# A change to a kernel

A Trainium2 kernel in raw Bass. Each change is traced through the code before it is run; then its result is given, and at the end why.

## The inputs

From the reference program:

~~~python
kernel_name = 'mk_vit_tower_cls_d2_tok_img256_r4_427aee'
~~~

The reference program's inputs, by name, type and shape:

~~~text
x: float32 [4, 3, 64, 64]
cls_tok: float32 [1, 1, 64]
L0_tok_ln1_g: float32 [192]
L0_tok_ln1_b: float32 [192]
L0_tok_W1: float32 [192, 64]
L0_tok_b1: float32 [64]
L0_tok_ln2_g: float32 [64]
L0_tok_ln2_b: float32 [64]
L0_tok_Wp1: float32 [64, 64]
L0_tok_bp1: float32 [64]
L0_tok_lnp_g: float32 [64]
L0_tok_lnp_b: float32 [64]
L0_tok_Wp2: float32 [64, 64]
L0_tok_bp2: float32 [64]
L0_attn_log_lambda_real: float32 [64]
L0_attn_lambda_imag: float32 [64]
L0_attn_log_dt: float32 [64]
L0_attn_B: float32 [64, 64]
L0_attn_C_real: float32 [64, 64]
L0_attn_C_imag: float32 [64, 64]
L0_ffn_Wq_pk: float32 [64, 512]
L0_ffn_pk_keys: float32 [2, 64, 8, 32]
L0_ffn_Wq: float32 [64, 512]
L0_ffn_keys_table: float32 [32768, 64]
L0_ffn_values_table: float32 [32768, 64]
L0_ffn_Wo: float32 [512, 64]
L1_attn_W1: float32 [64, 64]
L1_attn_W2: float32 [64, 64]
L1_attn_bias: float32 [64]
L1_attn_memory_weights: float32 [41, 64]
L1_ffn_Wr: float32 [64, 8]
L1_ffn_br: float32 [8]
L1_ffn_W1: float32 [8, 64, 64]
L1_ffn_b1: float32 [8, 64]
L1_ffn_g1: float32 [8, 64]
L1_ffn_be1: float32 [8, 64]
L1_ffn_m1: float32 [8, 64]
L1_ffn_v1: float32 [8, 64]
L1_ffn_W2: float32 [8, 64, 64]
L1_ffn_b2: float32 [8, 64]
L1_ffn_g2: float32 [8, 64]
L1_ffn_be2: float32 [8, 64]
L1_ffn_m2: float32 [8, 64]
L1_ffn_v2: float32 [8, 64]
L1_ffn_Wo: float32 [8, 64, 64]
L1_ffn_bo: float32 [8, 64]
~~~

## The kernel

This version passes the check below. Parts that the changes do not touch are left out, as marked.

~~~python
from collections import namedtuple
from contextlib import ExitStack
import concourse.bass as bass
from concourse import mybir
ALU = mybir.AluOpType
ACT = mybir.ActivationFunctionType
AX = mybir.AxisListType.X
F32 = mybir.dt.float32
BF16 = mybir.dt.bfloat16
NB = 4
D = 64
SEG = 64
REP = 3
T = 1 + REP * SEG
TOK = NB * SEG
FLAT = NB * (T - 1) + 1
CLS = FLAT - 1
TIMED = NB * T
HALF_F = [(0, 2 * (T - 1)), (2 * (T - 1), FLAT)]
HALF_T = [(0, 2 * T), (2 * T, TIMED)]
PATCH = 192
PC = PATCH // 2
EPS = 1e-5
TOP_LINKS = 13
BN_EPS = 1e-3
H = 8
NK = 64
TOPK = 16
DK = 32
GUARD = 60.0
SLACK = float(2 ** -22)
NEG = -3.0e38
STAIR = [TOPK // (a + 1) for a in range(TOPK)]
NCAND = sum(STAIR)
WIDE = FLAT + FLAT % 2
WH = WIDE // 2
TILE = 128
NTILE = (FLAT - 1) // TILE
JH = 32
CH = 16
GRP = 4
NTG = 2 * CH // GRP
ND, NE, NW = 4, 2, 4
TAPS = 40
PAIRS = (TAPS + 2) // 2
E_ = 8
EP = E_ // 2
C64 = dict(tok_b1=0, ln2_g=1, ln2_b=2, bp1=3, lnp_g=4, lnp_b=5, bp2=6, cls=7, l1_bias=8, m0=9,
           Wp1=10, Wp2=74, BT2=138, W1=266, W2=330, Wr=394, end=402)
C128 = dict(lr=0, li=1, ldt=2, CriT=3, CirT=67, end=131)
CC = dict(ident=0, m0=TILE, m1=2 * TILE, end=2 * TILE + T)
MOE_P = 10
SEMS = """
# ... lines 54 to 56 left out
ssm_exp ssm_n2 ssm_rn ssm_r2 ssm_r ssm_r0 ssm_rinv ssm_ri2 ssm_phase ssm_wc ssm_bx ssm_g ssm_q ssm_q2 ssm_y res_flat
pk_m pk_mc identb_ready sel_ready xst_ready sim_done sims_ready cut_e cut_es s0p_ready zinv_ready
s1h s1r s1m s1p_ready s0q_ready settled tr0_done tr0_read trz_done trz_read tr1_done tr1_read even_ready
b_ready d_ready e_ready w_ready w_used acc_read
tab0 tab1 tab2 tab3 tab4 tab5 tab6 tab7
timed_ready wst_ready kvh_ready q_done q_ready qk_done sc_ready nm_ready p_exp rec_ready p_ready pt_done pt_ready
vw_done vw_ready pv_done res_att
fir_w fir_pad fir_in fir_tot fir_tb fir_tbs fir_done res_fir
bn_sd bn_rec bn_ready
moe_feat moe_log moe_nm moe_le moe_gate moe_gt moe_gts moe_gb moe_gbs moe_h1 moe_a1 moe_h2 moe_a2 moe_w2g moe_y out_ready
out_done
""".split()
Semaphores = namedtuple("Semaphores", SEMS)
LN_SEMS = ("mean", "xc", "sq", "var", "std", "out")
LnSemaphores = namedtuple("LnSemaphores", LN_SEMS)
def tower(nc, xT, tokp, p64, p128, const, sel, pkw, table, wqo, fir, moe, moe_w, out):
    with ExitStack() as ctx:
        def sb(name, shape, dt=F32):
            return ctx.enter_context(nc.sbuf_tensor(name, shape, dt))
        ps = ctx.enter_context(nc.psum_tensor("ps", [128, 8, 512], F32))
        s = Semaphores(*[ctx.enter_context(nc.semaphore(n)) for n in SEMS])
        LN_BASE = dict(ln2=0, lnp=1, lns=2, lnf=3, lna=5, lnm=7)
        ln = LnSemaphores(*[ctx.enter_context(nc.semaphore("ln_" + n)) for n in LN_SEMS])
        kv = sb("kv", [128, H, WIDE])
        zbc = sb("zbc", [128, H, WIDE])
# ... lines 82 to 114 left out
        def col(name, n=1):
            return p64_sb[:, C64[name]:C64[name] + n]
        def par(name, n=1):
            return p128_sb[:, C128[name]:C128[name] + n]
        ident = const_sb[:, CC["ident"]:CC["ident"] + 128]
        mask0 = const_sb[:, CC["m0"]:CC["m0"] + TILE]
        mask1 = const_sb[0:T - TILE, CC["m1"]:CC["m1"] + T]
# ... lines 122 to 155 left out
        d_sb, e_sb, w_sb = ring[:, 0:ND], ring[:, ND:ND + NE], ring[:, ND + NE:ND + NE + NW]
        tab_in = [s.tab0, s.tab1, s.tab2, s.tab3, s.tab4, s.tab5, s.tab6, s.tab7]
        x2t = sb("x2t", [D, TIMED])
        rest = sb("rest", [D, TIMED])
        wqo_sb = sb("wqo_sb", [128, H, D])
        wst = sb("wst", [128, D])
        kvh = sb("kvh", [128, NB, T])
        q_sb = sb("q_sb", [D, NB, T])
        a0 = sb("a0", [TILE, NB, TILE])
        a1 = sb("a1", [T - TILE, NB, T])
        amax = sb("amax", [TILE, 2, NB])
        asum = sb("asum", [TILE, 2, NB])
        arec = sb("arec", [TILE, 2, NB])
        pt0 = sb("pt0", [TILE, NB, TILE])
        pt1 = sb("pt1", [TILE, NB, T - TILE])
        pt2 = sb("pt2", [T - TILE, NB, T - TILE])
        vw0 = sb("vw0", [TILE, NB, D])
        vw1 = sb("vw1", [T - TILE, NB, D])
        def settle(eng):
            eng.sem_inc(s.settled, 1)
# ... lines 176 to 193 left out
        def link(ins):
            nlink[0] += 1
            ins.then_inc(s.dve_chain, 1)
            dve.wait_ge(s.dve_chain, nlink[0])
        def ln_pe(k, src, ready, need, parts, banks):
            for i, (a, b) in enumerate(parts):
                pe.wait_ge(ready, need[i])
                nc.tensor.matmul(ps[0:D, banks[0] + i, 0:b - a], ones64[:], src[:, a:b],
                                 start=True, stop=True).then_inc(ln.mean, 1)
            for i, (a, b) in enumerate(parts):
                pe.wait_ge(ln.sq, LN_BASE[k] + i + 1)
                nc.tensor.matmul(ps[0:D, banks[1] + i, 0:b - a], ones64[:], lnw[:, 1, a:b],
                                 start=True, stop=True).then_inc(ln.var, 1)
        def ln_act(k, parts, banks):
            for i, (a, b) in enumerate(parts):
                act.wait_ge(ln.xc, LN_BASE[k] + i + 1)
                nc.scalar.activation(lnw[:, 1, a:b], lnw[:, 0, a:b], ACT.Square).then_inc(ln.sq, 1)
            for i, (a, b) in enumerate(parts):
                act.wait_ge(ln.var, LN_BASE[k] + i + 1)
                nc.scalar.activation(lnw[:, 2, a:b], ps[0:D, banks[1] + i, 0:b - a], ACT.Sqrt,
                                     bias=eps_sb[0:D, 0:1]).then_inc(ln.std, 1)
        def ln_dve(k, src, dst, parts, banks, affine=None):
            for i, (a, b) in enumerate(parts):
                dve.wait_ge(ln.mean, LN_BASE[k] + i + 1)
                nc.vector.tensor_tensor(lnw[:, 0, a:b], src[:, a:b], ps[0:D, banks[0] + i, 0:b - a],
                                        ALU.subtract).then_inc(ln.xc, 1)
            for i, (a, b) in enumerate(parts):
                dve.wait_ge(ln.std, LN_BASE[k] + i + 1)
                link(nc.vector.reciprocal(lnw[:, 2, a:b], lnw[:, 2, a:b]))
                last = nc.vector.tensor_tensor(dst[:, a:b], lnw[:, 0, a:b], lnw[:, 2, a:b], ALU.mult)
                if affine:
                    link(last)
                    last = nc.vector.tensor_scalar(dst[:, a:b], dst[:, a:b], affine[0], affine[1],
                                                   ALU.mult, ALU.add)
                last.then_inc(ln.out, 1)
# ... lines 229 to 252 left out
        def _(pool):
            n = [0]
            def pl(ins):
                n[0] += 1
                ins.then_inc(s.pool_chain, 1)
                pool.wait_ge(s.pool_chain, n[0])
# ... lines 259 to 264 left out
            def c(k):
                return sp_[:, k:k + 1]
            tt, ts, stt = nc.gpsimd.tensor_tensor, nc.gpsimd.tensor_scalar, nc.gpsimd.scalar_tensor_tensor
            pool.wait_ge(s.in_p128, 16)
            pool.wait_ge(s.ssm_exp, 2)
            pl(ts(c(DT), c(DT), 0.005, 0.1, ALU.max, ALU.min))
            pl(tt(c(AR), c(DT), c(EL), ALU.mult))
# ... lines 272 to 277 left out
            pl(tt(c(N2), c(OM), c(OM), ALU.mult))
            tt(c(N2), c(N2), c(AI2), ALU.add).then_inc(s.ssm_n2, 1)
            pl(tt(c(T1), c(AR2), c(AI2), ALU.add))
            pl(ts(c(T1), c(T1), -1.0, 1.0, ALU.mult, ALU.add))
            pl(tt(c(BRE), c(DT), c(OM), ALU.mult))
            pl(tt(c(BIM), c(DT), c(AI), ALU.mult))
            pool.wait_ge(s.ssm_rn, 1)
            pl(tt(c(ARE), c(T1), c(RN), ALU.mult))
            pl(tt(c(AIM), c(AI), c(RN), ALU.mult))
# ... lines 287 to 290 left out
            pl(tt(c(T1), c(AIM), c(AIM), ALU.mult))
            tt(c(R2), c(R2), c(T1), ALU.add).then_inc(s.ssm_r2, 1)
            pool.wait_ge(s.ssm_rinv, 1)
            pl(tt(c(T1), c(R2), c(RI), ALU.mult))
            pl(tt(c(R), c(R), c(T1), ALU.add))
            ts(c(R), c(R), 0.5, None, ALU.mult).then_inc(s.ssm_r, 1)
            pool.wait_ge(s.ssm_ri2, 1)
            pl(nc.gpsimd.memset(ph[:, 0, 0:1], 1.0))
            pl(nc.gpsimd.memset(ph[:, 1, 0:1], 0.0))
# ... lines 300 to 313 left out
            for lo, a, b, neg in ((0, BRE, BIM, False), (D, BIM, BRE, True)):
# ... lines 315 to 317 left out
                last = tt(pin[q, :], pin[q, :], pin2[q, :], ALU.subtract if neg else ALU.add)
                pl(last) if lo == 0 else last.then_inc(s.ssm_phase, 1)
            pool.wait_ge(s.ssm_phase, 1)
            pl(ts(wcs[0:D, 0, :], p128_sb[0:D, C128["CriT"]:C128["CriT"] + D], 1.0, None, ALU.mult))
            pl(ts(wcs[D:128, 0, :], p128_sb[D:128, C128["CriT"]:C128["CriT"] + D], -1.0, None, ALU.mult))
            ts(wcs[:, 1, :], par("CirT", D), -1.0, None, ALU.mult).then_inc(s.ssm_wc, 1)
            pool.wait_ge(s.ssm_g, NB)
            nc.gpsimd.memset(vq[:, 1, CLS:CLS + 1], 0.0)
            tt(vq[:, 1, 0:CLS].rearrange("p (b t) -> p b t", b=NB), g_sb[:, :, 1:T],
               ph[:, 1, 1:T].unsqueeze(1).broadcast_to([128, NB, T - 1]), ALU.mult).then_inc(s.ssm_q2, 1)
            nc.gpsimd.memset(s0t[:, :, FLAT:WIDE], -1.0)
            nc.gpsimd.memset(s1t[:, :, FLAT:WIDE], 0.0).then_inc(s.even_ready, 1)
            def pieces(u, n, rows):
                pool.wait_ge(s.s1h, n + 1)
                pool.wait_ge(s.s1p_ready, n + 1)
                tt(s1r[0:rows], sim[0:rows, u, H:2 * H].rearrange("p h (j k) -> p (h j) k", j=2),
                   s1p[0:rows, u, :, 0], ALU.subtract).then_inc(s.s1r, 1)
                pool.wait_ge(s.s1m, n + 1)
                tt(s1p[0:rows, u, :, 2], s1r[0:rows], s1p[0:rows, u, :, 1], ALU.subtract).then_inc(s.s1p_ready, 1)
                pool.wait_ge(s.s0p_ready, n + 1)
                tt(s0p[0:rows, u, :, 1], sim[0:rows, u, 0:H], cut[0:rows, 2].unsqueeze(2).broadcast_to([rows, H, NK]),
                   ALU.subtract).then_inc(s.s0q_ready, 1)
            pool.sem_inc(s.s1p_ready, 1)
            with pool.Fori(0, NTILE // 2) as i:
                for u in range(2):
                    pieces(u, 2 * i + u, TILE)
            pieces(0, NTILE, 1)
            pool.wait_ge(s.bn_rec, 1)
            prm = moe_sb[:].rearrange("p a (l k) -> p a l k", l=2)
            pl(tt(bn[:, 0], prm[:, :, :, 1], bn[:, 0], ALU.mult))
            pl(tt(bn[:, 2], prm[:, :, :, 0], prm[:, :, :, 3], ALU.subtract))
            pl(tt(bn[:, 2], bn[:, 2], bn[:, 0], ALU.mult))
            tt(bn[:, 1], bn[:, 2], prm[:, :, :, 2], ALU.add).then_inc(s.bn_ready, 1)
            pool.wait_ge(s.in_fir, 16)
            pool.wait_ge(s.w_used, NW + H * 2 * CH)
            nc.gpsimd.memset(xpad[:, :, 0:TAPS + 1], 0.0)
            pl(ts(firm, fir_sb[:, 0:PAIRS], fir_sb[:, PAIRS:PAIRS + 1], None, ALU.subtract))
# ... lines 355 to 359 left out
        def _(act_):
# ... lines 361 to 365 left out
            act.wait_ge(s.in_p128, 16)
            nc.scalar.activation(sp_[:, 0:1], par("lr"), ACT.Exp).then_inc(s.ssm_exp, 1)
            nc.scalar.activation(sp_[:, 1:2], par("ldt"), ACT.Exp).then_inc(s.ssm_exp, 1)
            act.wait_ge(s.tok_var, 1)
            nc.scalar.activation(tk[:, 2, 0], ps[0:PC, 1, 0:TOK], ACT.Sqrt, bias=eps_sb[0:PC, 0:1]).then_inc(s.tok_std, 1)
            act.wait_ge(s.in_p64, 16)
            act.wait_ge(s.tok_z, 1)
            nc.scalar.activation(tz[:, 0], ps[0:D, 2, 0:TOK], ACT.Identity, bias=col("tok_b1")).then_inc(s.tok_zb, 1)
            nc.scalar.copy(u_sb[:, TOK:TOK + 1], col("cls")).then_inc(s.cls_ready, 1)
            act.wait_ge(s.ssm_r2, 1)
            nc.scalar.activation(sp_[:, 13:14], sp_[:, 12:13], ACT.Sqrt).then_inc(s.ssm_r0, 1)
# ... lines 377 to 380 left out
            act.wait_ge(ln.out, LN_BASE["lnp"] + 1)
            nc.scalar.activation(tz[:, 4], tz[:, 3], ACT.Exp, scale=-1.0).then_inc(s.silu_e, 1)
            act.wait_ge(s.tok_o, 1)
            nc.scalar.activation(u_sb[:, 0:TOK], ps[0:D, 0, 0:TOK], ACT.Identity, bias=col("bp2")).then_inc(s.tok_ready, 1)
            ln_act("lns", [(0, TOK + 1)], (1, 2))
            act.wait_ge(s.in_sel, 16)
            nc.scalar.copy(sel_sb[:], sel_in).then_inc(s.sel_ready, 1)
            act.wait_ge(s.in_moe, 16)
            nc.scalar.activation(bn[:, 3], moe_sb[:].rearrange("p a (l k) -> p a l k", l=2)[:, :, :, 4], ACT.Sqrt,
                                 bias=eps_sb[:, 1:2]).then_inc(s.bn_sd, 1)
            act.wait_ge(s.in_const, 16)
            nc.scalar.copy(identb[:], ident).then_inc(s.identb_ready, 1)
            mv = m_sb[:].rearrange("p (g q k) -> p g q k", g=4, q=4)
            for q in range(4):
# ... lines 395 to 397 left out
            ln_act("lnf", HALF_F, (3, 5))
            def stage_tile(u, lo, rows):
                nc.scalar.copy(xst[:, u, 0:rows], x2[:, lo]).then_inc(s.xst_ready, 1)
            def scores_out(u, n, rows):
                act.wait_ge(s.sim_done, n + 1)
                for k in range(2):
                    nc.scalar.copy(sim[0:rows, u, 8 * k:8 * k + 8], ps[0:rows, k, :].rearrange("p (h k) -> p h k", k=NK)
                                   ).then_inc(s.sims_ready, 1)
                act.wait_ge(s.sims_ready, 2 * n + 2)
                nc.scalar.copy(s1p[0:rows, u, :, 0], sim[0:rows, u, H:2 * H].rearrange("p h (j k) -> p (h j) k", j=2)
                               ).then_inc(s.s1h, 1)
                act.wait_ge(s.s1r, n + 1)
                nc.scalar.copy(s1p[0:rows, u, :, 1], s1r[0:rows]).then_inc(s.s1m, 1)
            def turned_out(n, lo, rows):
                act.wait_ge(s.cut_e, n + 1)
                nc.scalar.activation(ez[0:rows, 1], ez[0:rows, 0], ACT.Exp).then_inc(s.cut_es, 1)
                act.wait_ge(s.tr0_done, n + 1)
                nc.scalar.copy(s0t[:, :, lo], ps[:, 2:4, :].rearrange("p a (h k) -> p (a h) k", h=4)[:, :, 0:rows]
                               ).then_inc(s.tr0_read, 1)
                act.wait_ge(s.tr1_done, n + 1)
                nc.scalar.copy(s1t[:, :, lo], ps[0:3 * JH, 6:8, :].bitcast(BF16).rearrange("p a (h k) -> p (a h) k", h=8)[:, :, 0:rows]
                               ).then_inc(s.tr1_read, 1)
                act.wait_ge(s.trz_done, n + 1)
                nc.scalar.copy(zbc[:, :, lo], ps[:, 4:6, :].rearrange("p a (h k) -> p (a h) k", h=4)[:, :, 0:rows]
                               ).then_inc(s.trz_read, 1)
            act.wait_ge(ln.out, LN_BASE["lnf"] + 2)
            stage_tile(0, slice(0, TILE), TILE)
# ... lines 425 to 433 left out
            scores_out(1, n + 1, TILE)
            turned_out(n, slice(n * TILE, n * TILE + TILE), TILE)
            stage_tile(0, slice(CLS, FLAT), 1)
            scores_out(0, NTILE, 1)
            turned_out(n + 1, slice(n * TILE + TILE, CLS), TILE)
            turned_out(NTILE, slice(CLS, FLAT), 1)
            with act.Fori(0, H) as h:
                for c in range(2 * CH):
                    act.wait_ge(s.d_ready, h * 2 * CH + c + 1)
                    nc.scalar.activation(e_sb[:, c % NE], d_sb[:, c % ND], ACT.Exp).then_inc(s.e_ready, 1)
                act.wait_ge(s.w_used, NW + (h + 1) * 2 * CH)
                nc.scalar.copy(kv[:, bass.ds(h, 1), :].rearrange("p o (a n) -> p (o a) n", a=2),
                               ps[:, 4:6, 0:WH]).then_inc(s.acc_read, 1)
            act.wait_ge(s.in_wqo, 16)
            act.sem_inc(s.vw_done, 1)
            with act.Fori(0, H) as h:
                act.wait_ge(s.vw_done, h + 1)
                nc.scalar.copy(wst[:].unsqueeze(1), wqo_sb[:, bass.ds(h, 1), :]).then_inc(s.wst_ready, 1)
                act.wait_ge(s.q_done, h + 1)
                nc.scalar.mul(q_sb[:].rearrange("p b t -> p (b t)").rearrange("p (a n) -> p a n", a=2),
                              ps[0:D, 0:2, 0:2 * T], float(D) ** -0.5).then_inc(s.q_ready, 1)
                act.wait_ge(s.nm_ready, h + 1)
                for b in range(NB):
                    nc.scalar.activation(a0[:, b], a0[:, b], ACT.Exp, bias=amax[:, 0, b:b + 1],
                                         accum_out=asum[:, 0, b:b + 1])
                    last = nc.scalar.activation(a1[:, b], a1[:, b], ACT.Exp, bias=amax[0:T - TILE, 1, b:b + 1],
                                                accum_out=asum[0:T - TILE, 1, b:b + 1])
                last.then_inc(s.p_exp, 1)
                act.wait_ge(s.pt_done, h + 1)
                nc.scalar.copy(pt0[:], ps[:, 5, :].rearrange("p (b i) -> p b i", b=NB))
                nc.scalar.copy(pt1[:], ps[:, 6, 0:NB * (T - TILE)].rearrange("p (b i) -> p b i", b=NB))
                nc.scalar.copy(pt2[:], ps[0:T - TILE, 7, 0:NB * (T - TILE)].rearrange("p (b i) -> p b i", b=NB)
                               ).then_inc(s.pt_ready, 1)
            ln_act("lna", HALF_T, (2, 4))
            act.wait_ge(s.fir_w, 1)
            for a in range(2):
                act.wait_ge(ln.out, LN_BASE["lna"] + a + 1)
                nc.scalar.copy(xpad[0:D, 2 * a:2 * a + 2, TAPS:TAPS + T],
                               xl[:, 2 * a * T:(2 * a + 2) * T].rearrange("p (b t) -> p b t", b=2)).then_inc(s.fir_in, 1)
            act.wait_ge(s.fir_tb, 1)
# ... lines 474 to 481 left out
            for p in range(EP):
# ... lines 483 to 489 left out
                if p == 0:
                    act.wait_ge(s.moe_gt, 1)
                    nc.scalar.copy(gt[:], ps[0:E_, 7, 0:T]).then_inc(s.moe_gts, 1)
                    act.wait_ge(s.moe_gb, 1)
                    nc.scalar.copy(gb.rearrange("p (c a) t -> p c (a t)", c=2), ps[:, 6:8, 0:2 * T]).then_inc(s.moe_gbs, 1)
        @block.vector
        def _(dve_):
# ... lines 497 to 507 left out
            for c in range(2):
                nc.vector.tensor_scalar(tk[:, 3, c], tk[:, 3, c], tokp_sb[:, c:c + 1], tokp_sb[:, 2 + c:3 + c],
                                        ALU.mult, ALU.add).then_inc(s.tok_xn, 1)
            dve.wait_ge(s.ssm_n2, 1)
            nc.vector.reciprocal(sp_[:, 8:9], sp_[:, 7:8]).then_inc(s.ssm_rn, 1)
            dve.wait_ge(s.in_p64, 16)
            ln_dve("ln2", tz[:, 0], tz[:, 1], [(0, TOK)], (3, 4), (col("ln2_g"), col("ln2_b")))
            dve.wait_ge(s.ssm_r0, 1)
            link(nc.vector.tensor_scalar(sp_[:, 20:21], sp_[:, 13:14], 1e-30, None, ALU.max))
            nc.vector.reciprocal(sp_[:, 14:15], sp_[:, 20:21]).then_inc(s.ssm_rinv, 1)
            ln_dve("lnp", tz[:, 2], tz[:, 3], [(0, TOK)], (6, 7), (col("lnp_g"), col("lnp_b")))
            dve.wait_ge(s.ssm_r, 1)
            link(nc.vector.tensor_scalar(sp_[:, 20:21], sp_[:, 13:14], 1e-30, None, ALU.max))
            nc.vector.reciprocal(sp_[:, 14:15], sp_[:, 20:21]).then_inc(s.ssm_ri2, 1)
            dve.wait_ge(s.silu_e, 1)
            link(nc.vector.tensor_scalar(tz[:, 4], tz[:, 4], 1.0, None, ALU.add))
# ... lines 524 to 564 left out
            def shaped(ap):
                return ap.rearrange("p (b t) -> p b t", b=NB)
# ... lines 567 to 571 left out
            def best_tile(u, n, rows):
                k = [0]
                sm, tp = sim[0:rows, u], top[0:rows]
                def lk(ins):
                    k[0] += 1
                    ins.then_inc(s.top_chain, 1)
                    dve.wait_ge(s.top_chain, n * TOP_LINKS + k[0])
                    settle(dve)
# ... lines 580 to 629 left out
                lk(nc.vector.reduce_sum(cut[0:rows, 0], ez[0:rows, 1], AX))
                nc.vector.reciprocal(zinv[0:rows, u], cut[0:rows, 0]).then_inc(s.zinv_ready, 1)
                assert k[0] == TOP_LINKS
            with dve.Fori(0, NTILE // 2) as i:
# ... lines 634 to 637 left out
            dve.wait_ge(s.even_ready, 1)
            dve.wait_ge(s.tr0_read, NTILE + 2)
            def add(h, c):
                dve.wait_ge(s.b_ready, h * 2 * CH + c + 1)
                nc.vector.tensor_tensor(d_sb[:, c % ND].rearrange("p (a n) -> p a n", a=2),
                                        ps[:, 2 * (c % 2):2 * (c % 2) + 2, 0:WH],
                                        s0t[:, bass.ds(h, 1), :].rearrange("p o (a n) -> p (o a) n", a=2),
                                        ALU.add).then_inc(s.d_ready, 1)
            def weigh(h, c):
                dve.wait_ge(s.e_ready, h * 2 * CH + c + 1)
                dve.wait_ge(s.w_used, h * 2 * CH + c + 1)
                nc.vector.scalar_tensor_tensor(w_sb[:, c % NW], d_sb[:, c % ND], 0.0, e_sb[:, c % NE],
                                               ALU.is_ge, ALU.mult).then_inc(s.w_ready, 1)
            def head(h, last):
                for c in range(2 * CH):
                    if c < 2 * CH - 1:
                        add(h, c + 1)
                    elif not last:
                        add(h + 1, 0)
                    weigh(h, c)
            add(0, 0)
            with dve.Fori(0, H - 1) as h:
                head(h, False)
            head(H - 1, True)
            with dve.Fori(0, H) as h:
                dve.wait_ge(s.acc_read, h + 2)
                dve.wait_ge(s.trz_read, NTILE + 2)
                kh, zh = kv[:, bass.ds(h, 1), :], zbc[:, bass.ds(h, 1), :]
                nc.vector.tensor_tensor(kvh[:, :, 1:T], kh[:, :, 0:CLS].rearrange("p o (b t) -> p (o b) t", b=NB),
                                        zh[:, :, 0:CLS].rearrange("p o (b t) -> p (o b) t", b=NB), ALU.mult)
                nc.vector.tensor_tensor(kvh[:, :, 0:1], kh[:, :, CLS:FLAT].broadcast_to([128, NB, 1]),
                                        zh[:, :, CLS:FLAT].broadcast_to([128, NB, 1]), ALU.mult).then_inc(s.kvh_ready, 1)
                dve.wait_ge(s.qk_done, h + 1)
                nc.vector.tensor_tensor(a0[:], ps[:, 2, :].rearrange("p (b j) -> p b j", b=NB),
                                        mask0.unsqueeze(1).broadcast_to([TILE, NB, TILE]), ALU.add)
                n1 = T - TILE
                nc.vector.tensor_tensor(a1[:].rearrange("p (a b) j -> p a b j", a=2),
                                        ps[0:n1, 3:5, 0:2 * T].rearrange("p a (b j) -> p a b j", b=2),
                                        mask1.unsqueeze(1).unsqueeze(1).broadcast_to([n1, 2, 2, T]),
                                        ALU.add).then_inc(s.sc_ready, 1)
                dve.wait_ge(s.sc_ready, h + 1)
                nc.vector.tensor_reduce(amax[:, 0], a0[:], AX, ALU.max, negate=True)
                nc.vector.tensor_reduce(amax[0:n1, 1], a1[:], AX, ALU.max, negate=True).then_inc(s.nm_ready, 1)
                dve.wait_ge(s.p_exp, h + 1)
                nc.vector.reciprocal(arec[:, 0], asum[:, 0])
                nc.vector.reciprocal(arec[0:n1, 1], asum[0:n1, 1]).then_inc(s.rec_ready, 1)
                dve.wait_ge(s.rec_ready, h + 1)
                nc.vector.tensor_tensor(a0[:], a0[:], arec[:, 0].unsqueeze(2).broadcast_to([TILE, NB, TILE]), ALU.mult)
                nc.vector.tensor_tensor(a1[:], a1[:], arec[0:n1, 1].unsqueeze(2).broadcast_to([n1, NB, T]),
                                        ALU.mult).then_inc(s.p_ready, 1)
                dve.wait_ge(s.vw_done, h + 2)
                nc.vector.tensor_copy(vw0[:], ps[:, 2, 0:NB * D].rearrange("p (b e) -> p b e", b=NB))
                nc.vector.tensor_copy(vw1[:], ps[0:n1, 3, 0:NB * D].rearrange("p (b e) -> p b e", b=NB)
                                      ).then_inc(s.vw_ready, 1)
                dve.wait_ge(s.pv_done, h + 1)
                rv = rest[:].rearrange("p (a n) -> p a n", a=2)
                nc.vector.tensor_tensor(rv, rv, ps[0:D, 0:2, 0:2 * T], ALU.add).then_inc(s.res_att, 1)
            ln_dve("lna", rest, xl, HALF_T, (2, 4))
            dve.wait_ge(s.fir_w, 1)
            for a in range(2):
                dve.wait_ge(ln.out, LN_BASE["lna"] + a + 1)
                nc.vector.tensor_copy(xpad[D:128, 2 * a:2 * a + 2, TAPS + 1:TAPS + T],
                                      xl[:, 2 * a * T:(2 * a + 2) * T].rearrange("p (b t) -> p b t", b=2)[:, :, 0:T - 1]
                                      ).then_inc(s.fir_pad, 1)
            link(nc.vector.reduce_sum(tot[:, 0], shaped(xl), AX))
            nc.vector.tensor_scalar(tot[:, 1], tot[:, 0], col("m0"), None, ALU.mult).then_inc(s.fir_tot, 1)
            dve.wait_ge(s.fir_tbs, 1)
            for b in range(NB):
# ... lines 706 to 708 left out
                nc.vector.scalar_tensor_tensor(r, ps[0:D, b // 2, (b % 2) * T:(b % 2 + 1) * T], tot[:, 2, b:b + 1], r,
                                               ALU.add, ALU.add).then_inc(s.res_fir, 1)
            ln_dve("lnm", rest, xl, HALF_T, (2, 4))
            dve.wait_ge(ln.out, LN_BASE["lnm"] + 2)
            nc.vector.reduce_sum(feat[:], shaped(xl).rearrange("p b t -> p t b"), AX).then_inc(s.moe_feat, 1)
            dve.wait_ge(s.moe_log, 1)
            for f, rows in ((0, TILE), (1, T - TILE)):
# ... lines 716 to 733 left out
        def _(pe_):
# ... lines 735 to 764 left out
            for i, (a, b) in enumerate(HALF_F):
                mm(ps[0:D, 1 + i, 0:b - a], wcs[:, 0, :], vq[:, 0, a:b], start=True, stop=False)
                mm(ps[0:D, 1 + i, 0:b - a], wcs[:, 1, :], vq[:, 1, a:b], start=False, stop=True).then_inc(s.ssm_y, 1)
            pe.wait_ge(s.in_keys, 16)
            pe.wait_ge(s.silu_out, 1)
# ... lines 770 to 777 left out
            ln_pe("lnf", res, s.res_flat, [1, 2], HALF_F, (3, 5))
            def scores(u, n, rows):
                pe.wait_ge(s.xst_ready, n + 1)
                pe.wait_ge(s.sims_ready, 2 * n)
                for k in range(2):
                    last = mm(ps[0:rows, k, :], xst[:, u, 0:rows], m_sb[:, 512 * k:512 * k + 512], start=True, stop=True)
                last.then_inc(s.sim_done, 1)
            def turn(u, n, rows):
# ... lines 786 to 799 left out
                pe.wait_ge(s.zinv_ready, n + 1)
                pe.wait_ge(s.trz_read, n + 1)
                for h in range(H):
                    last = mm(ps[:, 4 + h // 4, (h % 4) * 128:(h % 4) * 128 + rows],
# ... lines 804 to 820 left out
            pe.wait_ge(s.even_ready, 1)
            pe.wait_ge(s.trz_read, NTILE + 2)
            def spread(h, c, free):
                if free:
                    pe.wait_ge(s.d_ready, h * 2 * CH + c - 1)
                for a in range(2):
                    last = mm(ps[:, 2 * (c % 2) + a, 0:WH], sel_sb[:, c % CH],
                              s1t[:, bass.ds(2 * h + c // CH, 1), a * WH:(a + 1) * WH], start=True, stop=True)
                last.then_inc(s.b_ready, 1)
            def gather(h, c):
                if c == 0:
                    pe.wait_ge(s.acc_read, h + 1)
                if c % GRP == 0:
                    pe.wait_ge(tab_in[c // GRP], 16 * (h + 1))
                pe.wait_ge(s.w_ready, h * 2 * CH + c + 1)
                for a in range(2):
                    last = mm(ps[:, 4 + a, 0:WH], tab_sb[:, c // GRP, c % GRP], w_sb[:, c % NW, a * WH:(a + 1) * WH],
                              start=(c == 0), stop=(c == 2 * CH - 1))
                last.then_inc(s.w_used, 1)
            def pe_head(h, last):
                for c in range(2 * CH):
                    if c < 2 * CH - 3:
                        spread(h, c + 3, True)
                    elif not last:
                        spread(h + 1, c - (2 * CH - 3), True)
                    gather(h, c)
            pe.sem_inc(s.acc_read, 1)
            spread(0, 0, False)
            spread(0, 1, False)
            spread(0, 2, True)
            with pe.Fori(0, H - 1) as h:
                pe_head(h, False)
            pe_head(H - 1, True)
            n1 = T - TILE
            pe.wait_ge(s.timed_ready, 2)
            pe.sem_inc(s.res_att, 1)
            with pe.Fori(0, H) as h:
                pe.wait_ge(s.wst_ready, h + 1)
                pe.wait_ge(s.res_att, h + 1)
                settle(pe)
                for a, (lo, hi) in enumerate(HALF_T):
                    last = mm(ps[0:D, a, 0:2 * T], wst[0:D], x2t[:, lo:hi], start=True, stop=True)
                last.then_inc(s.q_done, 1)
                pe.wait_ge(s.q_ready, h + 1)
                pe.wait_ge(s.kvh_ready, h + 1)
                for b in range(NB):
                    mm(ps[:, 2, b * TILE:(b + 1) * TILE], q_sb[:, b, 0:TILE], kvh[0:D, b, 0:TILE], start=True, stop=True)
                for b in range(NB):
                    last = mm(ps[0:n1, 3 + b // 2, (b % 2) * T:(b % 2) * T + T], q_sb[:, b, TILE:T], kvh[0:D, b],
                              start=True, stop=True)
                last.then_inc(s.qk_done, 1)
                pe.wait_ge(s.sc_ready, h + 1)
                for b in range(NB):
                    mm(ps[:, 2, b * D:(b + 1) * D], kvh[D:128, b, 0:TILE], wst[D:128], start=True, stop=True)
                for b in range(NB):
                    last = mm(ps[0:n1, 3, b * D:(b + 1) * D], kvh[D:128, b, TILE:T], wst[D:128], start=True, stop=True)
                last.then_inc(s.vw_done, 1)
                pe.wait_ge(s.p_ready, h + 1)
                for b in range(NB):
                    nc.tensor.transpose(ps[:, 5, b * TILE:(b + 1) * TILE], a0[:, b], ident)
                    nc.tensor.transpose(ps[:, 6, b * n1:(b + 1) * n1], a1[:, b, 0:TILE], ident[0:n1, 0:n1])
                    last = nc.tensor.transpose(ps[0:n1, 7, b * n1:(b + 1) * n1], a1[:, b, TILE:T], ident[0:n1, 0:n1])
                last.then_inc(s.pt_done, 1)
                pe.wait_ge(s.pt_ready, h + 1)
                pe.wait_ge(s.vw_ready, h + 1)
                settle(pe)
                for b in range(NB):
                    y = ps[0:D, b // 2, (b % 2) * T:(b % 2) * T + T]
                    mm(y[:, 0:TILE], vw0[:, b], pt0[:, b], start=True, stop=True)
                    mm(y[:, TILE:T], vw0[:, b], pt1[:, b], start=True, stop=False)
                    last = mm(y[:, TILE:T], vw1[:, b], pt2[:, b], start=False, stop=True)
                last.then_inc(s.pv_done, 1)
            ln_pe("lna", rest, s.res_att, [H + 1, H + 1], HALF_T, (2, 4))
            pe.wait_ge(s.fir_w, 1)
            for a in range(2):
                pe.wait_ge(s.fir_in, a + 1)
                pe.wait_ge(s.fir_pad, a + 1)
                for k in range(PAIRS):
                    last = mm(ps[0:D, a, 0:2 * T], firw[:, k], xpad[:, 2 * a:2 * a + 2, TAPS - 2 * k:TAPS - 2 * k + T],
# ... lines 900 to 907 left out
            def layer1(p):
                if p:
                    pe.wait_ge(s.moe_a1, p)
                for a, (lo, hi) in enumerate(HALF_T):
                    last = mm(ps[:, a, 0:2 * T], w1m[:, p * 128:(p + 1) * 128], xl[:, lo:hi], start=True, stop=True)
                last.then_inc(s.moe_h1, 1)
# ... lines 914 to 945 left out
def layouts(inp):
# ... lines 947 to 951 left out
    two = lambda v: v.reshape(2, PC, -1).transpose(1, 0, 2).reshape(PC, -1)
    a["tokp"] = np.concatenate([two(f["L0_tok_ln1_g"]), two(f["L0_tok_ln1_b"]), two(f["L0_tok_W1"])], axis=1)
    c1 = lambda v: v.reshape(D, 1)
    BT = f["L0_attn_B"].T
# ... lines 956 to 983 left out
    both = lambda v: np.concatenate([v, v])
# ... lines 985 to 1002 left out
def kernel(**inputs):
# ... lines 1004 to 1009 left out
    for name, a in layouts(inputs).items():
        arrays[f"in_{name}"] = a
        args[name] = nc.dram_tensor(f"in_{name}", a.shape, _mybir.dt.from_np(a.dtype), kind="ExternalInput").ap()
    out = nc.dram_tensor("out", (D, TIMED), F32, kind="ExternalOutput").ap()
# ... lines 1014 to 1017 left out
~~~

## The check

Each version is built for the chip and then run in the instruction-level simulator with its race detector on. The run must end, and the outputs must be finite and agree with the reference within bounds. A version can fail by a data race, a semaphore race, a deadlock, NaN or inf, wrong values, a read of memory that it has not written, or a refusal by the build. The simulator fills memory that was never written with NaN and refuses most reads of bytes that still belong to an earlier tile. The race detector takes semaphore waits and drains, with what follows from them, as order. Queue order serves between TensorE's matmuls and transposes, except in the row-tile case below; on another engine it does not order a compute instruction's write after an earlier compute instruction's read, whatever the distance. It also counts as data races, when nothing orders them, two engines on one PSUM bank and 32-partition quadrant, reads included; two matmuls from different row tiles of one tiling mode into one bank and quadrant; and two Pool instructions in which different Q7 cores both read or both write the same 16 partitions, the cores being counted from each operand's start partition. A wait on an engine's compute instruction covers its earlier compute instructions. Most reads of SBUF or PSUM bytes last written under another tensor's name are refused, padding included.

## Change 1, to the kernel above

~~~diff
--- before.py
+++ after.py
@@ -41,6 +41,10 @@
 GRP = 4
 NTG = 2 * CH // GRP
 ND, NE, NW = 4, 2, 4
+HALF_CH = CH
+Q_AT, QK_AT, VW_AT, PT_AT, Y_AT = 0, 2, 6, 10, 12
+QS_AT, EXP_AT, VS_AT, PTS_AT = 2, 7, 9, 12
+MASK_AT, REC_AT, RES_AT = 4, 8, 14
 TAPS = 40
 PAIRS = (TAPS + 2) // 2
 E_ = 8
@@ -342,6 +346,20 @@
                 for u in range(2):
                     pieces(u, 2 * i + u, TILE)
             pieces(0, NTILE, 1)
+            with pool.Fori(0, H) as h:
+                pool.wait_ge(s.acc_read, h + 2)
+                pool.wait_ge(s.vw_done, 2 * h + 1)
+                kh, zh = kv[:, bass.ds(h, 1), :], zbc[:, bass.ds(h, 1), :]
+                tt(kvh[:, :, 1:T], kh[:, :, 0:CLS].rearrange("p o (b t) -> p (o b) t", b=NB),
+                   zh[:, :, 0:CLS].rearrange("p o (b t) -> p (o b) t", b=NB), ALU.mult)
+                tt(kvh[:, :, 0:1], kh[:, :, CLS:FLAT].broadcast_to([128, NB, 1]),
+                   zh[:, :, CLS:FLAT].broadcast_to([128, NB, 1]), ALU.mult).then_inc(s.kvh_ready, 1)
+                for a in range(2):
+                    b2 = slice(2 * a, 2 * a + 2)
+                    pool.wait_ge(s.rec_ready, 2 * h + a + 1)
+                    tt(a0[:, b2], a0[:, b2], arec[:, 0, b2].unsqueeze(2).broadcast_to([TILE, 2, TILE]), ALU.mult)
+                    tt(a1[:, b2], a1[:, b2], arec[0:T - TILE, 1, b2].unsqueeze(2).broadcast_to([T - TILE, 2, T]),
+                       ALU.mult).then_inc(s.p_ready, 1)
             pool.wait_ge(s.bn_rec, 1)
             prm = moe_sb[:].rearrange("p a (l k) -> p a l k", l=2)
             pl(tt(bn[:, 0], prm[:, :, :, 1], bn[:, 0], ALU.mult))
@@ -437,33 +455,60 @@
             scores_out(0, NTILE, 1)
             turned_out(n + 1, slice(n * TILE + TILE, CLS), TILE)
             turned_out(NTILE, slice(CLS, FLAT), 1)
-            with act.Fori(0, H) as h:
-                for c in range(2 * CH):
-                    act.wait_ge(s.d_ready, h * 2 * CH + c + 1)
-                    nc.scalar.activation(e_sb[:, c % NE], d_sb[:, c % ND], ACT.Exp).then_inc(s.e_ready, 1)
-                act.wait_ge(s.w_used, NW + (h + 1) * 2 * CH)
-                nc.scalar.copy(kv[:, bass.ds(h, 1), :].rearrange("p o (a n) -> p (o a) n", a=2),
-                               ps[:, 4:6, 0:WH]).then_inc(s.acc_read, 1)
-            act.wait_ge(s.in_wqo, 16)
-            act.sem_inc(s.vw_done, 1)
-            with act.Fori(0, H) as h:
-                act.wait_ge(s.vw_done, h + 1)
+            def head_weights(h):
+                act.wait_ge(s.vw_done, 2 * h + 1)
                 nc.scalar.copy(wst[:].unsqueeze(1), wqo_sb[:, bass.ds(h, 1), :]).then_inc(s.wst_ready, 1)
-                act.wait_ge(s.q_done, h + 1)
-                nc.scalar.mul(q_sb[:].rearrange("p b t -> p (b t)").rearrange("p (a n) -> p a n", a=2),
-                              ps[0:D, 0:2, 0:2 * T], float(D) ** -0.5).then_inc(s.q_ready, 1)
-                act.wait_ge(s.nm_ready, h + 1)
-                for b in range(NB):
+            def queries_out(h, a):
+                act.wait_ge(s.q_done, 2 * h + a + 1)
+                nc.scalar.mul(q_sb[:, 2 * a:2 * a + 2].rearrange("p b t -> p (b t)"), ps[0:D, 6, 0:2 * T],
+                              float(D) ** -0.5).then_inc(s.q_ready, 1)
+            def values_out(h, a):
+                act.wait_ge(s.vw_done, 2 * h + a + 2)
+                nc.scalar.copy(vw0[:, 2 * a:2 * a + 2], ps[:, 6, 0:2 * D].rearrange("p (b e) -> p b e", b=2))
+                nc.scalar.copy(vw1[:, 2 * a:2 * a + 2],
+                               ps[0:T - TILE, 6, 2 * D:4 * D].rearrange("p (b e) -> p b e", b=2)
+                               ).then_inc(s.vw_ready, 1)
+            def prob_exps(h, a):
+                act.wait_ge(s.nm_ready, 2 * h + a + 1)
+                for b in range(2 * a, 2 * a + 2):
                     nc.scalar.activation(a0[:, b], a0[:, b], ACT.Exp, bias=amax[:, 0, b:b + 1],
                                          accum_out=asum[:, 0, b:b + 1])
                     last = nc.scalar.activation(a1[:, b], a1[:, b], ACT.Exp, bias=amax[0:T - TILE, 1, b:b + 1],
                                                 accum_out=asum[0:T - TILE, 1, b:b + 1])
                 last.then_inc(s.p_exp, 1)
-                act.wait_ge(s.pt_done, h + 1)
-                nc.scalar.copy(pt0[:], ps[:, 5, :].rearrange("p (b i) -> p b i", b=NB))
-                nc.scalar.copy(pt1[:], ps[:, 6, 0:NB * (T - TILE)].rearrange("p (b i) -> p b i", b=NB))
-                nc.scalar.copy(pt2[:], ps[0:T - TILE, 7, 0:NB * (T - TILE)].rearrange("p (b i) -> p b i", b=NB)
+            def probs_out(h, a):
+                n1, b2 = T - TILE, slice(2 * a, 2 * a + 2)
+                act.wait_ge(s.pt_done, 2 * h + a + 1)
+                nc.scalar.copy(pt0[:, b2], ps[:, 6, 0:2 * TILE].rearrange("p (b i) -> p b i", b=2))
+                nc.scalar.copy(pt1[:, b2], ps[:, 6, 2 * TILE:2 * T].rearrange("p (b i) -> p b i", b=2))
+                nc.scalar.copy(pt2[:, b2], ps[0:n1, 7, 0:2 * n1].rearrange("p (b i) -> p b i", b=2)
                                ).then_inc(s.pt_ready, 1)
+            def attend(h, c):
+                a, k = c // HALF_CH, c % HALF_CH
+                if c == 0:
+                    head_weights(h)
+                for at, step in ((QS_AT, queries_out), (EXP_AT, prob_exps), (VS_AT, values_out), (PTS_AT, probs_out)):
+                    if k == at:
+                        step(h, a)
+            def sums_out(h):
+                act.wait_ge(s.w_used, NW + (h + 1) * 2 * CH)
+                nc.scalar.copy(kv[:, bass.ds(h, 1), :].rearrange("p o (a n) -> p (o a) n", a=2),
+                               ps[:, 4:6, 0:WH]).then_inc(s.acc_read, 1)
+            def exps(h, before):
+                for c in range(2 * CH):
+                    act.wait_ge(s.d_ready, h * 2 * CH + c + 1)
+                    nc.scalar.activation(e_sb[:, c % NE], d_sb[:, c % ND], ACT.Exp).then_inc(s.e_ready, 1)
+                    if before is not None:
+                        if c == 1:
+                            sums_out(before)
+                        attend(before, c)
+            act.wait_ge(s.in_wqo, 16)
+            exps(0, None)
+            with act.Fori(0, H - 1) as i:
+                exps(i + 1, i)
+            sums_out(H - 1)
+            for c in range(2 * CH):
+                attend(H - 1, c)
             ln_act("lna", HALF_T, (2, 4))
             act.wait_ge(s.fir_w, 1)
             for a in range(2):
@@ -648,50 +693,45 @@
                 dve.wait_ge(s.w_used, h * 2 * CH + c + 1)
                 nc.vector.scalar_tensor_tensor(w_sb[:, c % NW], d_sb[:, c % ND], 0.0, e_sb[:, c % NE],
                                                ALU.is_ge, ALU.mult).then_inc(s.w_ready, 1)
-            def head(h, last):
+            def mask_scores(h, a):
+                n1, b2 = T - TILE, slice(2 * a, 2 * a + 2)
+                dve.wait_ge(s.qk_done, 2 * h + a + 1)
+                nc.vector.tensor_tensor(a0[:, b2], ps[:, 6, 0:2 * TILE].rearrange("p (b j) -> p b j", b=2),
+                                        mask0.unsqueeze(1).broadcast_to([TILE, 2, TILE]), ALU.add)
+                nc.vector.tensor_tensor(a1[:, b2], ps[0:n1, 7, 0:2 * T].rearrange("p (b j) -> p b j", b=2),
+                                        mask1.unsqueeze(1).broadcast_to([n1, 2, T]), ALU.add).then_inc(s.sc_ready, 1)
+                dve.wait_ge(s.sc_ready, 2 * h + a + 1)
+                nc.vector.tensor_reduce(amax[:, 0, b2], a0[:, b2], AX, ALU.max, negate=True)
+                nc.vector.tensor_reduce(amax[0:n1, 1, b2], a1[:, b2], AX, ALU.max, negate=True).then_inc(s.nm_ready, 1)
+            def invert_sums(h, a):
+                n1, b2 = T - TILE, slice(2 * a, 2 * a + 2)
+                dve.wait_ge(s.p_exp, 2 * h + a + 1)
+                nc.vector.reciprocal(arec[:, 0, b2], asum[:, 0, b2])
+                nc.vector.reciprocal(arec[0:n1, 1, b2], asum[0:n1, 1, b2]).then_inc(s.rec_ready, 1)
+            def to_residual(h, a):
+                lo, hi = HALF_T[a]
+                dve.wait_ge(s.pv_done, 2 * h + a + 1)
+                nc.vector.tensor_tensor(rest[:, lo:hi], rest[:, lo:hi], ps[0:D, 7, 0:2 * T], ALU.add).then_inc(s.res_att, 1)
+            def attend(h, c):
+                for at, step in ((MASK_AT, mask_scores), (REC_AT, invert_sums), (RES_AT, to_residual)):
+                    if c % HALF_CH == at:
+                        step(h, c // HALF_CH)
+            def head(h, before, last):
                 for c in range(2 * CH):
                     if c < 2 * CH - 1:
                         add(h, c + 1)
                     elif not last:
                         add(h + 1, 0)
                     weigh(h, c)
+                    if before is not None:
+                        attend(before, c)
             add(0, 0)
-            with dve.Fori(0, H - 1) as h:
-                head(h, False)
-            head(H - 1, True)
-            with dve.Fori(0, H) as h:
-                dve.wait_ge(s.acc_read, h + 2)
-                dve.wait_ge(s.trz_read, NTILE + 2)
-                kh, zh = kv[:, bass.ds(h, 1), :], zbc[:, bass.ds(h, 1), :]
-                nc.vector.tensor_tensor(kvh[:, :, 1:T], kh[:, :, 0:CLS].rearrange("p o (b t) -> p (o b) t", b=NB),
-                                        zh[:, :, 0:CLS].rearrange("p o (b t) -> p (o b) t", b=NB), ALU.mult)
-                nc.vector.tensor_tensor(kvh[:, :, 0:1], kh[:, :, CLS:FLAT].broadcast_to([128, NB, 1]),
-                                        zh[:, :, CLS:FLAT].broadcast_to([128, NB, 1]), ALU.mult).then_inc(s.kvh_ready, 1)
-                dve.wait_ge(s.qk_done, h + 1)
-                nc.vector.tensor_tensor(a0[:], ps[:, 2, :].rearrange("p (b j) -> p b j", b=NB),
-                                        mask0.unsqueeze(1).broadcast_to([TILE, NB, TILE]), ALU.add)
-                n1 = T - TILE
-                nc.vector.tensor_tensor(a1[:].rearrange("p (a b) j -> p a b j", a=2),
-                                        ps[0:n1, 3:5, 0:2 * T].rearrange("p a (b j) -> p a b j", b=2),
-                                        mask1.unsqueeze(1).unsqueeze(1).broadcast_to([n1, 2, 2, T]),
-                                        ALU.add).then_inc(s.sc_ready, 1)
-                dve.wait_ge(s.sc_ready, h + 1)
-                nc.vector.tensor_reduce(amax[:, 0], a0[:], AX, ALU.max, negate=True)
-                nc.vector.tensor_reduce(amax[0:n1, 1], a1[:], AX, ALU.max, negate=True).then_inc(s.nm_ready, 1)
-                dve.wait_ge(s.p_exp, h + 1)
-                nc.vector.reciprocal(arec[:, 0], asum[:, 0])
-                nc.vector.reciprocal(arec[0:n1, 1], asum[0:n1, 1]).then_inc(s.rec_ready, 1)
-                dve.wait_ge(s.rec_ready, h + 1)
-                nc.vector.tensor_tensor(a0[:], a0[:], arec[:, 0].unsqueeze(2).broadcast_to([TILE, NB, TILE]), ALU.mult)
-                nc.vector.tensor_tensor(a1[:], a1[:], arec[0:n1, 1].unsqueeze(2).broadcast_to([n1, NB, T]),
-                                        ALU.mult).then_inc(s.p_ready, 1)
-                dve.wait_ge(s.vw_done, h + 2)
-                nc.vector.tensor_copy(vw0[:], ps[:, 2, 0:NB * D].rearrange("p (b e) -> p b e", b=NB))
-                nc.vector.tensor_copy(vw1[:], ps[0:n1, 3, 0:NB * D].rearrange("p (b e) -> p b e", b=NB)
-                                      ).then_inc(s.vw_ready, 1)
-                dve.wait_ge(s.pv_done, h + 1)
-                rv = rest[:].rearrange("p (a n) -> p a n", a=2)
-                nc.vector.tensor_tensor(rv, rv, ps[0:D, 0:2, 0:2 * T], ALU.add).then_inc(s.res_att, 1)
+            head(0, None, False)
+            with dve.Fori(0, H - 2) as i:
+                head(i + 1, i, False)
+            head(H - 1, H - 2, True)
+            for c in range(2 * CH):
+                attend(H - 1, c)
             ln_dve("lna", rest, xl, HALF_T, (2, 4))
             dve.wait_ge(s.fir_w, 1)
             for a in range(2):
@@ -837,60 +877,78 @@
                     last = mm(ps[:, 4 + a, 0:WH], tab_sb[:, c // GRP, c % GRP], w_sb[:, c % NW, a * WH:(a + 1) * WH],
                               start=(c == 0), stop=(c == 2 * CH - 1))
                 last.then_inc(s.w_used, 1)
-            def pe_head(h, last):
+            n1 = T - TILE
+            def queries(h, a):
+                if a == 0:
+                    pe.wait_ge(s.wst_ready, h + 1)
+                    settle(pe)
+                lo, hi = HALF_T[a]
+                mm(ps[0:D, 6, 0:2 * T], wst[0:D], x2t[:, lo:hi], start=True, stop=True).then_inc(s.q_done, 1)
+            def scores(h, a):
+                pe.wait_ge(s.q_ready, 2 * h + a + 1)
+                pe.wait_ge(s.res_att, 2 * h + a + 1)
+                if a == 0:
+                    pe.wait_ge(s.kvh_ready, h + 1)
+                for b in range(2):
+                    mm(ps[:, 6, b * TILE:(b + 1) * TILE], q_sb[:, 2 * a + b, 0:TILE], kvh[0:D, 2 * a + b, 0:TILE],
+                       start=True, stop=True)
+                for b in range(2):
+                    last = mm(ps[0:n1, 7, b * T:(b + 1) * T], q_sb[:, 2 * a + b, TILE:T], kvh[0:D, 2 * a + b],
+                              start=True, stop=True)
+                last.then_inc(s.qk_done, 1)
+            def values(h, a):
+                pe.wait_ge(s.sc_ready, 2 * h + a + 1)
+                for b in range(2):
+                    mm(ps[:, 6, b * D:(b + 1) * D], kvh[D:128, 2 * a + b, 0:TILE], wst[D:128], start=True, stop=True)
+                for b in range(2):
+                    at = 2 * D + b * D
+                    last = mm(ps[0:n1, 6, at:at + D], kvh[D:128, 2 * a + b, TILE:T], wst[D:128], start=True, stop=True)
+                last.then_inc(s.vw_done, 1)
+            def turn_probs(h, a):
+                pe.wait_ge(s.vw_ready, 2 * h + a + 1)
+                pe.wait_ge(s.p_ready, 2 * h + a + 1)
+                for b in range(2):
+                    at = 2 * TILE + b * n1
+                    nc.tensor.transpose(ps[:, 6, b * TILE:(b + 1) * TILE], a0[:, 2 * a + b], ident)
+                    nc.tensor.transpose(ps[:, 6, at:at + n1], a1[:, 2 * a + b, 0:TILE], ident[0:n1, 0:n1])
+                    last = nc.tensor.transpose(ps[0:n1, 7, b * n1:(b + 1) * n1], a1[:, 2 * a + b, TILE:T], ident[0:n1, 0:n1])
+                last.then_inc(s.pt_done, 1)
+            def output(h, a):
+                pe.wait_ge(s.pt_ready, 2 * h + a + 1)
+                settle(pe)
+                for b in range(2):
+                    y = ps[0:D, 7, b * T:(b + 1) * T]
+                    mm(y[:, 0:TILE], vw0[:, 2 * a + b], pt0[:, 2 * a + b], start=True, stop=True)
+                    mm(y[:, TILE:T], vw0[:, 2 * a + b], pt1[:, 2 * a + b], start=True, stop=False)
+                    last = mm(y[:, TILE:T], vw1[:, 2 * a + b], pt2[:, 2 * a + b], start=False, stop=True)
+                last.then_inc(s.pv_done, 1)
+            def attend(h, c):
+                for at, step in ((Q_AT, queries), (QK_AT, scores), (VW_AT, values), (PT_AT, turn_probs), (Y_AT, output)):
+                    if c % HALF_CH == at:
+                        step(h, c // HALF_CH)
+            def pe_head(h, before, last):
                 for c in range(2 * CH):
                     if c < 2 * CH - 3:
                         spread(h, c + 3, True)
                     elif not last:
                         spread(h + 1, c - (2 * CH - 3), True)
                     gather(h, c)
+                    if before is not None:
+                        attend(before, c)
+            pe.wait_ge(s.timed_ready, 2)
             pe.sem_inc(s.acc_read, 1)
+            pe.sem_inc(s.res_att, 1)
+            pe.sem_inc(s.vw_done, 1)
             spread(0, 0, False)
             spread(0, 1, False)
             spread(0, 2, True)
-            with pe.Fori(0, H - 1) as h:
-                pe_head(h, False)
-            pe_head(H - 1, True)
-            n1 = T - TILE
-            pe.wait_ge(s.timed_ready, 2)
-            pe.sem_inc(s.res_att, 1)
-            with pe.Fori(0, H) as h:
-                pe.wait_ge(s.wst_ready, h + 1)
-                pe.wait_ge(s.res_att, h + 1)
-                settle(pe)
-                for a, (lo, hi) in enumerate(HALF_T):
-                    last = mm(ps[0:D, a, 0:2 * T], wst[0:D], x2t[:, lo:hi], start=True, stop=True)
-                last.then_inc(s.q_done, 1)
-                pe.wait_ge(s.q_ready, h + 1)
-                pe.wait_ge(s.kvh_ready, h + 1)
-                for b in range(NB):
-                    mm(ps[:, 2, b * TILE:(b + 1) * TILE], q_sb[:, b, 0:TILE], kvh[0:D, b, 0:TILE], start=True, stop=True)
-                for b in range(NB):
-                    last = mm(ps[0:n1, 3 + b // 2, (b % 2) * T:(b % 2) * T + T], q_sb[:, b, TILE:T], kvh[0:D, b],
-                              start=True, stop=True)
-                last.then_inc(s.qk_done, 1)
-                pe.wait_ge(s.sc_ready, h + 1)
-                for b in range(NB):
-                    mm(ps[:, 2, b * D:(b + 1) * D], kvh[D:128, b, 0:TILE], wst[D:128], start=True, stop=True)
-                for b in range(NB):
-                    last = mm(ps[0:n1, 3, b * D:(b + 1) * D], kvh[D:128, b, TILE:T], wst[D:128], start=True, stop=True)
-                last.then_inc(s.vw_done, 1)
-                pe.wait_ge(s.p_ready, h + 1)
-                for b in range(NB):
-                    nc.tensor.transpose(ps[:, 5, b * TILE:(b + 1) * TILE], a0[:, b], ident)
-                    nc.tensor.transpose(ps[:, 6, b * n1:(b + 1) * n1], a1[:, b, 0:TILE], ident[0:n1, 0:n1])
-                    last = nc.tensor.transpose(ps[0:n1, 7, b * n1:(b + 1) * n1], a1[:, b, TILE:T], ident[0:n1, 0:n1])
-                last.then_inc(s.pt_done, 1)
-                pe.wait_ge(s.pt_ready, h + 1)
-                pe.wait_ge(s.vw_ready, h + 1)
-                settle(pe)
-                for b in range(NB):
-                    y = ps[0:D, b // 2, (b % 2) * T:(b % 2) * T + T]
-                    mm(y[:, 0:TILE], vw0[:, b], pt0[:, b], start=True, stop=True)
-                    mm(y[:, TILE:T], vw0[:, b], pt1[:, b], start=True, stop=False)
-                    last = mm(y[:, TILE:T], vw1[:, b], pt2[:, b], start=False, stop=True)
-                last.then_inc(s.pv_done, 1)
-            ln_pe("lna", rest, s.res_att, [H + 1, H + 1], HALF_T, (2, 4))
+            pe_head(0, None, False)
+            with pe.Fori(0, H - 2) as i:
+                pe_head(i + 1, i, False)
+            pe_head(H - 1, H - 2, True)
+            for c in range(2 * CH):
+                attend(H - 1, c)
+            ln_pe("lna", rest, s.res_att, [2 * H, 2 * H + 1], HALF_T, (2, 4))
             pe.wait_ge(s.fir_w, 1)
             for a in range(2):
                 pe.wait_ge(s.fir_in, a + 1)
~~~

### Trace

1. The hunks.
- Constants: new slot positions `*_AT` within a half-head, `HALF_CH = 16`.
- Pool: new loop over h. It writes `kvh` from `kv`, `zbc` and scales `a0`, `a1` by `arec`. It waits on `acc_read`, `vw_done`, `rec_ready` and increments `kvh_ready`, `p_ready`.
- ACT: attention of head h is interleaved into the exps of head h+1, in halves a = 0, 1. It reads banks 6 and 7 and takes over the `vw0`/`vw1` copies. The seed of `vw_done` is removed.
- DVE: `mask_scores`, `invert_sums`, `to_residual` per half, banks 6 and 7. The waits on `acc_read`, `trz_read`, `rec_ready`, `vw_done` leave with the removed block.
- PE: `queries`, `scores`, `values`, `turn_probs`, `output` per half, banks 6 and 7. It seeds `acc_read`, `res_att`, `vw_done`. `ln_pe("lna")` needs become `[16, 17]`.

2. Shapes. T = 193, n1 = 65, 2T = 386 columns, inside a 512-column bank. `values` fills bank 6 columns 0:256. `turn_probs` uses 0:256, 256:321 and 321:386, which `probs_out` reads as `2 * TILE:2 * T`. These agree. The Pool operands are all SBUF and start at partition 0, and each core stays on its own partitions.

3. Counts. `vw_done` is the seed plus one per half: 2 after `values(0,0)`, 3 after `values(0,1)`. `values_out` waits 2h+a+2, giving 2, 3 and finally 17. `head_weights(h)` and the Pool wait 2h+1, which for h = 1 is 3, i.e. `values(0,1)`, the last reader of `wst` and `kvh`. `res_att` ends at 17; `to_residual(7,0)` brings it to 16 and `(7,1)` to 17, matching the needs. `scores(h,a)` waits 2h+a+1, the previous half's `to_residual`. `acc_read` ≥ h+2 means `sums_out(h)` is done. All match.

4. Does moving `sums_out(h)` behind exps 0 and 1 of head h+1 deadlock? `gather(h+1, 0)` waits for `acc_read` h+2. Exp 1 needs `add(h+1, 1)`, which needs `spread(h+1, 1)`, issued at c = 30 of head h, before that gather. DVE issues `add(h+1,1)` before `weigh(h+1,0)`. `sums_out` needs only `gather(h, 31)`. No cycle.

5. Does the interleave deadlock inside a half? Slot c on PE is `spread(c+3)`, which needs `add(c+1)`, then `gather(c)`, which needs `weigh(c)` and so exp(c).
- `queries` at PE 0 needs `head_weights` at ACT 0, after exp 0, before `sums_out`. Available.
- `scores` at PE 2 needs `queries_out` at ACT 2, which needs PE 0. `kvh_ready` needs `sums_out` at ACT 1.
- `mask_scores` at DVE 4 needs PE 2. `values` at PE 6 needs DVE 4. `prob_exps` at ACT 7 needs DVE 4. `invert_sums` at DVE 8 needs ACT 7. `values_out` at ACT 9 needs PE 6.
- `turn_probs` at PE 10 needs ACT 9 and Pool. `probs_out` at ACT 12 needs PE 10.
- `output` at PE 12 needs ACT 12, which follows exp 12, needing `add(12)` and `spread(12)` from PE 9. `to_residual` at DVE 14 needs PE 12.
Every dependence points to an earlier or reachable slot.

6. Bank 6 in sequence. `queries` write, `queries_out` read (`q_done`), `scores` write (`q_ready`), `mask_scores` read (`qk_done`), `values` write (`sc_ready`), `values_out` read (`vw_done`), `turn_probs` write (`vw_ready`), `probs_out` read (`pt_done`). The next `queries` has no wait of its own, but `output` earlier on PE holds `pe.wait_ge(s.pt_ready, 2 * h + a + 1)`, which closes it. `mask_scores` and `values_out` are ordered through `values`.

7. Are there row-tile conflicts in bank 6? `scores` reads operands on partitions 0:64 and `values` on 64:128. Between them lies `qk_done` → DVE → `sc_ready`, which orders completion. From `values` to the next `queries` (rows 0:64), the waits on `vw_ready` and `pt_ready` intervene. In `values` all four matmuls share rows 64:128. The four `start=True` groups in one bank accumulate nothing. In `output`, each `start=True`, `start=False` pair is adjacent, so the second matmul adds onto set bits.

8. Bank 7 in sequence. `scores` write, DVE read, `turn_probs` write (after `sc_ready` in `values`), ACT read, `output` write (`pt_ready`), `to_residual` read (`pv_done`), next `scores` write (`res_att`). For the first use, the `s1t` copy from banks 6:8 precedes the `zbc` copy on ACT, and PE waits `trz_read` ≥ NTILE+2, which covers it.

9. Pool's read of `zbc` lost the `trz_read` wait. `acc_read` ≥ 2 comes from `sums_out(0)` on ACT, later than the `zbc` copies, so it is covered. Pool's two `kvh` writes are disjoint. PE's `kvh_ready` wait covers both.

10. SBUF rewrites.
- `a0`/`a1` half a, rewritten by `mask_scores(h+1,a)`: behind `qk_done`, which is behind `res_att`, `pv_done`, `pt_done` of earlier work. That covers the transposes and Pool's `p_ready`.
- `amax`: read by `prob_exps(h,a)`, and DVE waits `p_exp` in `invert_sums`.
- `arec`: read by Pool. The rewrite follows `qk_done` of the next head, behind PE's `p_ready` wait.
- `asum`: the rewrite is behind `nm_ready`, a later DVE increment.
- `q_sb`, `vw0`, `pt0`: each rewrite waits on a later PE increment.
- Exp in place after the reduce: `nm_ready`. Pool after exp: `p_exp` then `rec_ready`.
- `rest[:, lo:hi]`, DVE to DVE across heads: `scores(h+1,a)` waits `res_att` ≥ 2h+a+3, covering `to_residual(h,a)`, then `pv_done`.

11. `wst` rewrite. `queries(h,1)` precedes `values(h,1)` on PE, so `vw_done` 2h+3 covers both readers.

12. Can a wait be met by different increments? The seeds are sequencer increments, and the Trainium skill's "PSUM — Partial Sum Buffer" warns that such an increment does not signal completion of earlier engine work. The seed of `vw_done` guards only the first writes of `wst` and `kvh`, which have no earlier reader in the printed code. The real increments follow `head_weights(0)`, itself waiting on the seed. The `res_att` seed precedes `pv_done`. Each value has one source.

13. Does moving `pe.wait_ge(s.timed_ready, 2)` ahead of the first `spread` block? The producer of `timed_ready` and of `x2t`, `rest` is left out. No increment is printed after the DVE head loop's start, on DVE, ACT or Pool, so no printed line makes it depend on the spreads. Whether `in_wqo` and the attention tiles are independent of the gather phase also lies partly in omitted lines. As printed, they are separate `sb` tensors.

14. `lna` uses banks 2 to 5. ACT's last read of banks 4:6, `sums_out(7)`, is covered by `kvh_ready` 8. `ln_dve` on half 0 waits `ln.mean`, behind `res_att` 16. The new `scores` definition comes after the earlier calls are traced.

15. Forecast. No printed access is left unordered and no cycle appears. The riskiest new access is `queries` writing bank 6 without its own wait, closed by `pe.wait_ge(s.pt_ready, 2 * h + a + 1)` in `output`. The residual risk is a race or hang from omitted lines (step 13). The version should pass.

Verdict before the run: it passes the check (chance of passing: 66 in 100).

### Result

The version passed the check.

## Why change 1 passed

A near version failed with a data race:

~~~text
PsumBankConflict: PSUM bank conflict (core 0): PE WRITE(ps) and the earlier PE WRITE(ps) both use PSUM bank 6, partitions 0-31, and nothing orders them: the earlier instruction is PE instruction #426 and engine PE is only synchronized with PE instructions through #416. PSUM collision: two Tensor Engine matmuls from different row tiles (stationary operands at SBUF partitions 0 and 64, tiling mode 64x128) write the same PSUM bank quadrant (partitions 0-127 and 0-127) without ordering. The PE array runs different row tiles of one tiling mode concurrently; on trn2 this is NRT error 1004 (PSUM_COLLISION) at 4 or more fp32 columns per matmul and silently wrong sums at 1-2 columns.
[cut]
~~~

From that version to this one (the hunks that bear on the fault; 8 others are left out):

~~~diff
--- before.py
+++ after.py
@@ -696,5 +696,5 @@
             def mask_scores(h, a):
                 n1, b2 = T - TILE, slice(2 * a, 2 * a + 2)
-                dve.wait_ge(s.qk_done, 2 * h + a + 2)
+                dve.wait_ge(s.qk_done, 2 * h + a + 1)
                 nc.vector.tensor_tensor(a0[:, b2], ps[:, 6, 0:2 * TILE].rearrange("p (b j) -> p b j", b=2),
                                         mask0.unsqueeze(1).broadcast_to([TILE, 2, TILE]), ALU.add)
@@ -885,5 +885,5 @@
                 lo, hi = HALF_T[a]
                 mm(ps[0:D, 6, 0:2 * T], wst[0:D], x2t[:, lo:hi], start=True, stop=True).then_inc(s.q_done, 1)
-            def scores_values(h, a):
+            def scores(h, a):
                 pe.wait_ge(s.q_ready, 2 * h + a + 1)
                 pe.wait_ge(s.res_att, 2 * h + a + 1)
@@ -894,11 +894,15 @@
                        start=True, stop=True)
                 for b in range(2):
-                    mm(ps[0:n1, 7, b * T:(b + 1) * T], q_sb[:, 2 * a + b, TILE:T], kvh[0:D, 2 * a + b], start=True, stop=True)
-                for b in range(2):
-                    at = 2 * TILE + b * D
-                    mm(ps[:, 6, at:at + D], kvh[D:128, 2 * a + b, 0:TILE], wst[D:128], start=True, stop=True)
-                    last = mm(ps[0:n1, 6, at + 2 * D:at + 3 * D], kvh[D:128, 2 * a + b, TILE:T], wst[D:128],
+                    last = mm(ps[0:n1, 7, b * T:(b + 1) * T], q_sb[:, 2 * a + b, TILE:T], kvh[0:D, 2 * a + b],
                               start=True, stop=True)
                 last.then_inc(s.qk_done, 1)
+            def values(h, a):
+                pe.wait_ge(s.sc_ready, 2 * h + a + 1)
+                for b in range(2):
+                    mm(ps[:, 6, b * D:(b + 1) * D], kvh[D:128, 2 * a + b, 0:TILE], wst[D:128], start=True, stop=True)
+                for b in range(2):
+                    at = 2 * D + b * D
+                    last = mm(ps[0:n1, 6, at:at + D], kvh[D:128, 2 * a + b, TILE:T], wst[D:128], start=True, stop=True)
+                last.then_inc(s.vw_done, 1)
             def turn_probs(h, a):
                 pe.wait_ge(s.vw_ready, 2 * h + a + 1)
~~~

The tightest place is bank 6. `scores` writes `ps[:, 6, b * TILE:(b + 1) * TILE]` with stationary `q_sb` on partitions 0:64, and `values` writes `ps[:, 6, b * D:(b + 1) * D]` with stationary `kvh[D:128, ...]` on 64:128. The rule is in the Trainium skill, "PSUM — Partial Sum Buffer": different row tiles cannot use one bank at the same time, and software must synchronize them. The message agrees.

The near version's `scores_values` issued both groups with no wait between them, the values at `at = 2 * TILE + b * D`. Disjoint columns did not help, since the unit is bank and quadrant. The message names bank 6, stationary operands at partitions 0 and 64, and the earlier write, PE instruction #426, as unordered, with PE synchronized only through #416.

Here `pe.wait_ge(s.sc_ready, 2 * h + a + 1)` opens `values`. `sc_ready` comes from the second add of `mask_scores`, which waited on `qk_done` at `2 * h + a + 1`, incremented by the last score matmul. So the scores have completed, and DVE has read columns 0:256, before `values` overwrites them. The original kernel guarded the same pair in banks 2 and 3 with `pe.wait_ge(s.sc_ready, h + 1)`. No chip run is reported.

The trace in hindsight. The forecast was right. Step 7 decided it, with the chain `qk_done`, DVE, `sc_ready` between the two row tiles; step 15 ranked the `queries` write as riskiest instead. Step 4 holds: `spread(h+1, 1)` is issued at c = 30 of head h, so exps 0 and 1, and `sums_out(h)` behind them on ACT, do not need `gather(h+1, 0)`. Step 6's "no wait of its own" is loose: for `a == 0`, `queries` also waits on `wst_ready`. Step 13 rested on left-out lines for `timed_ready`, `x2t` and `rest`, as did step 12's "no earlier reader"; the simulator pass settles both for the check.

To carry over. When matmuls are repacked into fewer PSUM banks, list each bank's writers with the start partition of their stationary operand. Wherever that changes row tile within one tiling mode and one quadrant (0 to 64 here), find a semaphore wait or an explicit drain that covers the earlier matmul's completion; separate columns and queue order do not serve.
